# A change to a kernel

A Trainium2 kernel in raw Bass. Each change is traced through the code before it is run; then its result is given, and at the end why.

## The inputs

From the reference program:

~~~python
kernel_name = 'mk_pixart_seq_d4_seqx_r4_32abc5'
~~~

The reference program's inputs, by name, type and shape:

~~~text
x: float32 [16, 256, 256]
cond_1024: float32 [16, 256]
ctx_1024: float32 [16, 77, 256]
mask_BxS2_bf1: bool [16, 77]
mask_SxS_bk0: bool [256, 256]
L0_xcond_adaLN_W: float32 [256, 2304]
L0_xcond_adaLN_b: float32 [2304]
L0_xcond_norm1_w: float32 [256]
L0_xcond_qkv_W: float32 [256, 768]
L0_xcond_attn_out_W: float32 [256, 256]
L0_xcond_normc_w: float32 [256]
L0_xcond_cq_W: float32 [256, 256]
L0_xcond_ck_W: float32 [256, 256]
L0_xcond_cv_W: float32 [256, 256]
L0_xcond_co_W: float32 [256, 256]
L0_xcond_norm2_w: float32 [256]
L0_xcond_mlp_W1: float32 [256, 1024]
L0_xcond_mlp_b1: float32 [1024]
L0_xcond_mlp_W2: float32 [1024, 256]
L0_xcond_mlp_b2: float32 [256]
L1_xcond_Wq: float32 [256, 256]
L1_xcond_bq: float32 [256]
L1_xcond_Wkv: float32 [256, 512]
L1_xcond_bkv: float32 [512]
L1_xcond_Wp: float32 [256, 256]
L1_xcond_bp: float32 [256]
L1_xcond_Wss_q: float32 [256, 512]
L1_xcond_bss_q: float32 [512]
L1_xcond_Wss_kv: float32 [256, 512]
L1_xcond_bss_kv: float32 [512]
L2_xcond_W_mod: float32 [256, 1536]
L2_xcond_b_mod: float32 [1536]
L2_xcond_W_qkv: float32 [256, 768]
L2_xcond_b_qkv: float32 [768]
L2_xcond_W_proj: float32 [256, 256]
L2_xcond_b_proj: float32 [256]
L2_xcond_W_qc: float32 [256, 256]
L2_xcond_b_qc: float32 [256]
L2_xcond_W_kvc: float32 [256, 512]
L2_xcond_b_kvc: float32 [512]
L2_xcond_W_cproj: float32 [256, 256]
L2_xcond_b_cproj: float32 [256]
L2_xcond_W_mlp1: float32 [256, 1024]
L2_xcond_b_mlp1: float32 [1024]
L2_xcond_W_mlp2: float32 [1024, 256]
L2_xcond_b_mlp2: float32 [256]
L3_xcond_ln1_w: float32 [512, 256]
L3_xcond_ln1_b: float32 [512]
L3_xcond_ln2_w: float32 [512, 256]
L3_xcond_ln2_b: float32 [512]
L3_xcond_ln3_w: float32 [512, 256]
L3_xcond_ln3_b: float32 [512]
L3_xcond_qkv_w: float32 [768, 256]
L3_xcond_sa_out_w: float32 [256, 256]
L3_xcond_q_w: float32 [256, 256]
L3_xcond_k_w: float32 [256, 256]
L3_xcond_v_w: float32 [256, 256]
L3_xcond_ca_out_w: float32 [256, 256]
L3_xcond_ffn_w1: float32 [1024, 256]
L3_xcond_ffn_b1: float32 [1024]
L3_xcond_ffn_w2: float32 [256, 1024]
L3_xcond_ffn_b2: float32 [256]
~~~

## The kernel

This version passes the check below. Parts that the changes do not touch are left out, as marked.

~~~python
from contextlib import ExitStack
import concourse.bass as bass
from concourse import mybir
F32 = mybir.dt.float32
F32R = mybir.dt.float32r
BF16 = mybir.dt.bfloat16
U8 = mybir.dt.uint8
ALU = mybir.AluOpType
ACT = mybir.ActivationFunctionType
AX_X = mybir.AxisListType.X
P = 128
B, S, D = 16, 256, 256
H, HD = 16, 16
CTX = 77
CTXP = CTX + 1
FF = 4 * D
TC = S // P
FC = D // P
FFC = FF // P
# ... lines 20 to 26 stand in the diff
VW = 32
HG = P // VW
NG = H // HG
HALVES = 2
class Block:
    def __init__(self, kind, mod=None, rope=False, mask=False, gate=None, qkv_bias=False, out_bias=False,
                 ctx=None, ctx_mod=None, gelu=None):
        self.kind, self.mod, self.rope, self.mask, self.gate = kind, mod, rope, mask, gate
        self.qkv_bias, self.out_bias, self.ctx, self.ctx_mod, self.gelu = qkv_bias, out_bias, ctx, ctx_mod, gelu
# ... lines 36 to 40 left out
        self.all = blocks * PER_LOOP
        self.attn = [k for k, b in enumerate(self.all) if b.kind != "mlp"]
# ... lines 43 to 58 left out
N_MOD = 10
N_GATE = 5
def score_uses(blk):
    return PAIRS if blk.kind == "self" else PAIRS // 2
LAG = 0.0
def block_parts(layer, k):
    blk = layer.all[k]
# ... lines 66 to 72 stand in the diff
        middle = [("qkv", 0), ("stkQ", 0), ("stkQ", 1), ("S", 0), ("S", 1), ("stkQ", 2), ("stkQ", 3), ("mx", 0)]
        middle += [("S", 2), ("maxT", 0), ("S", 3), ("mx", 1), ("ST", 0), ("maxT", 1), ("ST", 1)]
    else:
        context = []
        middle = [("qkv", 0), ("qkv", 1)] + [(name, j) for j in range(2) for name in ("stkQ", "stkK")]
        middle += [("S", 0), ("S", 1), ("qkv", 2), ("stkQ", 2), ("stkK", 2), ("S", 2), ("S", 3), ("mx", 0), ("stkQ", 3), ("stkK", 3)]
        middle += [("S", 4), ("maxT", 0), ("S", 5), ("ST", 0), ("S", 6), ("ST", 1), ("S", 7), ("mx", 1), ("ST", 2), ("maxT", 1), ("ST", 3)]
    if blk.out_bias:
        middle.insert(middle.index(("S", 0)), ("xb", 0))
    if blk.kind == "cross":
# ... lines 83 to 89 stand in the diff
    for k, (context, entry, middle, last) in enumerate(parts):
        blk = layer.all[k]
        if k not in entered:
            out += entry[:-1] + context + entry[-1:]
        elif blk.kind != "cross":
            pass
        else:
            out += entry
# ... lines 98 to 101 left out
        if blk.kind == "self":
            norm, products, stacks = parts[k + 1][0][:2], parts[k + 1][0][2:3], parts[k + 1][0][3:]
# ... lines 104 to 110 left out
    blk = layer.all[k]
    n = score_uses(blk) // HALVES if blk.kind != "mlp" else 0
    entry = (k, "xT", 0)
# ... lines 114 to 127 left out
def weights(layer, k, name, j):
    blk = layer.all[k]
    whole = blk.kind == "self"
    mask = 0.5 if blk.mask else 0.0
    if name == "qkv":
        if whole and j == 2:
            return [("pe", 1.8), ("dve", 0.8) if blk.qkv_bias else ("act", 1.0)]
        return [("pe", 1.8), ("dve", 2.9 if blk.rope else 2.0 if blk.qkv_bias or not whole else 1.6)]
    return {"cp": [("act", 0.2)], "ln": [("dve", 1.2), ("pool", 0.7)], "nx": [("dve", 0.7)],
            "xT": [("pe", 0.5), ("act", 0.6 if blk.mod is None else 1.0)],
# ... lines 138 to 155 stand in the diff
        best = None
        for s in range(SLOTS):
            if not left[s]:
                continue
            k, name, j = left[s][0]
            if name == "ST" and owner not in (None, s):
                continue
            t = max([LAG * s] + [end[(s, *need)] + HOP for need in needs(layer, k, name, j)])
            ring = "gen" if name in GEN_STEPS else "score" if name in ("S", "ST") else None
            depth = GEN if ring == "gen" else 2
            if ring and len(rings[ring]) >= depth:
# ... lines 167 to 185 stand in the diff
def head_group(blk, u):
# ... lines 187 to 192 stand in the diff
GEN_STEPS = ("xT", "cT", "qkv", "stkQ", "stkK", "maxT", "oX", "atT", "out", "up", "down")
PROBS = 4
class Plan:
    def __init__(self, layer):
        self.layer, self.steps = layer, schedule(layer)
# ... lines 198 to 201 left out
        self.pv = {}
# ... lines 203 to 206 left out
        for step in self.steps:
# ... lines 208 to 221 left out
            if name == "W":
                for u in group_fills(layer.all[k], j):
                    reader[(k, s, "ST", u)] = len(self.weighed)
                self.weighed[step] = len(self.weighed)
                if j == 0:
                    self.pv[(k, s)] = len(self.pv)
        assert n_gen % depth == 0 and len(users) % 2 == 0 and len(fills) % PROBS == 0 and users[-2:] == ["ST", "ST"]
# ... lines 229 to 242 stand in the diff
        n += 1
    if blk.ctx == "norm":
        n += 2
    return n + HALVES + HALVES
def dit_stack(nc, a):
# ... lines 248 to 254 left out
    with keep:
        def sb(name, shape, dt=F32, stack=keep):
            return stack.enter_context(nc.sbuf_tensor(name, shape, dt))
        def sem(name):
            return keep.enter_context(nc.semaphore(name))
        score = [keep.enter_context(nc.psum_tensor(f"score{b}", [P, 2, 512], F32)) for b in range(2)]
        pv = keep.enter_context(nc.psum_tensor("pv", [P, NG // HALVES, S], F32))
        gen = [keep.enter_context(nc.psum_tensor(f"gen{b}", [P, 512], F32)) for b in range(GEN)]
        ident = sb("ident", [P, P])
# ... lines 264 to 334 left out
                    def link(ins):
                        links[0] += 1
                        ins.then_inc(pro_link, 1)
                        dve.wait_ge(pro_link, links[0])
# ... lines 339 to 418 left out
        krow = per_slot("krow", [1, 4, CTXP], BF16)
        kcol = per_slot("kcol", [CTX, 1])
        gate = per_slot("gate", [P, 3, D])
        qk_tok = per_slot("qk_tok", [P, TC, 2, H, 4, HD], F32R)
        q_stack = per_slot("q_stack", [P, PAIRS, S], F32R)
        k_stack = per_slot("k_stack", [P, PAIRS, 2, S], F32R)
        v_one = per_slot("v_one", [P, TC, H, VW])
        row_max = per_slot("row_max", [P, TC, H])
        max_tok = per_slot("max_tok", [P, TC, P], F32R)
        maxT = per_slot("maxT", [P, S], F32R)
        rsum = per_slot("rsum", [P, TC, H])
        at = xhat
        atT = xnT
        hT = per_slot("hT", [P, FFC, S])
        oT = hT
        delta = at
# ... lines 435 to 452 left out
        block_of = {"qkv": "self", "so": "self", "cq": "cross", "ckv": "cross", "co": "cross", "w1": "mlp", "w2": "mlp",
                    "b2": "mlp", "b1": "mlp"}
        out_bias = {"self": "so", "cross": "co", "mlp": "b2"}
        kinds = ["self", "cross", "mlp"]
        w_loaded = {kind: sem(f"w_loaded_{kind}") for kind in kinds}
        x_loaded = [sem(f"x_loaded{s}") for s in range(SLOTS)]
        ctx_loaded = [sem(f"ctx_loaded{s}") for s in range(SLOTS)]
# ... lines 460 to 466 stand in the diff
        rstd_ready = [sem(f"rstd_ready{s}") for s in range(SLOTS)]
        xhat_ready = [sem(f"xhat_ready{s}") for s in range(SLOTS)]
        c_var_ready = [sem(f"c_var_ready{s}") for s in range(SLOTS)]
        c_rstd_ready = [sem(f"c_rstd_ready{s}") for s in range(SLOTS)]
        chat_ready = [sem(f"chat_ready{s}") for s in range(SLOTS)]
        split_ready = [sem(f"split_ready{s}") for s in range(SLOTS)]
        max_tok_ready = [sem(f"max_tok_ready{s}") for s in range(SLOTS)]
        max_rows_ready = [sem(f"max_rows_ready{s}") for s in range(SLOTS)]
        gated = [sem(f"gated{s}") for s in range(SLOTS)]
        biased = [sem(f"biased{s}") for s in range(SLOTS)]
        gen_full = [sem(f"gen_full{b}") for b in range(GEN)]
        gen_moved = [sem(f"gen_moved{b}") for b in range(GEN)]
        score_full = [sem(f"score_full{b}") for b in range(2)]
        max_done = [sem(f"max_done{b}") for b in range(2)]
        exp_done = [sem(f"exp_done{b}") for b in range(2)]
        weighed = sem("weighed")
        pv_moved = sem("pv_moved")
        dve_link = sem("dve_link")
# ... lines 485 to 497 left out
        class Counts:
            def __init__(self, li, it):
                self.li, self.it, self.layer, self.plan = li, it, LAYERS[li], plans[li]
            def val(self, what, n):
                start = 1 if what in FROM_ONE else 0
                return self.it * self.plan.count[what] + (base[self.li][what] + n + start)
# ... lines 504 to 509 left out
            def first(self, k):
                return k % self.layer.nb == 0
            def cnorm(self, k):
# ... lines 513 to 515 left out
            def wait_normed(self, eng, k, s):
                eng.wait_ge(xhat_ready[s], self.val("block", k + 1))
            def attn(self, k):
                return self.layer.attn.index(k)
            def wait_moved(self, eng, step):
                b, n = self.plan.gen[step]
                eng.wait_ge(gen_moved[b], self.val(f"gen{b}", n + 1))
            def wait_filled(self, eng, step):
                b, n = self.plan.gen[step]
                eng.wait_ge(gen_full[b], self.val(f"gen{b}", n + 1))
                return gen[b], gen_moved[b]
            def wait_scores(self, eng, step):
                b, n_max, n_exp, _ = self.plan.score[step]
                eng.wait_ge(score_full[b], self.val("score", n_max + n_exp + 1))
                return b
        def gates_through(counts, k):
            before = sum(layer.gates > 0 for layer in LAYERS[0:counts.li])
# ... lines 533 to 538 stand in the diff
                def load_kind(li, kind):
                    if not weight_dmas(li, kind):
                        return
                    before = [j for j in range(li) if weight_dmas(j, kind)]
                    if before:
                        j = before[-1]
                        k = [b.kind for b in LAYERS[j].blocks].index(kind)
                        for s in range(SLOTS):
                            sp.wait_ge(x_ready[s], base[j]["block"] + (ROUNDS - 1) * LAYERS[j].nb + k + 1)
# ... lines 548 to 552 left out
                def load_ctx(s, seq):
                    sp.dma_start(ctx_in[s][:, :], a["ctx"][seq]).then_inc(ctx_loaded[s], 16)
                def load_gate(layer, s, seq):
                    src = gates_dram[seq, layer.gate0 * D:(layer.gate0 + layer.gates) * D].partition_broadcast(P)
                    sp.dma_start(gate[s][:, 0:layer.gates, :].rearrange("p g d -> p (g d)"), src).then_inc(gate_loaded[s], 16)
# ... lines 558 to 563 left out
                def serve(counts, k, s, name, j, final):
                    li, layer = counts.li, counts.layer
                    blk, seq, after = layer.all[k], counts.batch(k, s), counts.batch(k + layer.nb, s)
                    more = not final or k + layer.nb < len(layer.all)
                    if more and counts.first(k) and name == ("xb" if blk.out_bias else "out"):
                        if blk.out_bias:
                            sp.wait_ge(biased[s], counts.val("biased", counts.biased(k)))
                        else:
                            sp.wait_ge(x_ready[s], counts.val("block", k + 1))
                        load_x(li, s, after)
# ... lines 574 to 580 stand in the diff
                            load_gate(layer, s, after)
                for li, layer in enumerate(LAYERS):
                    start = blocks_before[li]
                    for s in range(SLOTS):
                        if li:
                            prev = LAYERS[li - 1]
                            last = blocks_before[li - 1] + (ROUNDS - 1) * prev.nb
                            sp.wait_ge(x_ready[s], last + 1)
# ... lines 589 to 592 left out
                    for s in range(SLOTS):
                        if li:
                            sp.wait_ge(x_ready[s], last + 1 + [b.kind for b in prev.blocks].index("cross"))
                        load_ctx(s, s)
                    for s in range(SLOTS):
                        if layer.gates:
                            if li:
                                sp.wait_ge(x_ready[s], start)
# ... lines 601 to 610 left out
                            serve(counts, *step, False)
                    counts = Counts(li, ITERS - 1)
                    for step in counts.plan.steps:
                        serve(counts, *step, True)
                for s in range(SLOTS):
# ... lines 616 to 622 stand in the diff
                    return gen[b], gen_full[b]
                def fill_scores(counts, step):
                    b, n_max, n_exp, before = counts.plan.score[step]
                    if before == "S":
                        pe.wait_ge(max_done[b], counts.val(f"max{b}", n_max))
                    else:
                        pe.wait_ge(exp_done[b], counts.val(f"exp{b}", n_exp))
                    return score[b], score_full[b]
                def project(out, xT, weight, cols):
                    for fc in range(FC):
                        mm = pe.matmul(out, xT[:, fc], weight[:, fc, cols], start=fc == 0, stop=fc == FC - 1)
                    return mm
                def transpose_tokens(counts, step, src):
                    buf, full = fill(counts, step)
                    for fc in range(FC):
                        for c in range(TC):
                            mm = pe.transpose(buf[:, fc * S + c * P:fc * S + c * P + P], src[:, c, fc * P:fc * P + P], ident[:, :])
                    mm.then_inc(full, 1)
                def transpose_ctx(counts, k, s, blk):
                    if blk.ctx == "norm":
                        pe.wait_ge(chat_ready[s], counts.val("cnorm", counts.cnorm(k)))
# ... lines 644 to 665 left out
                def stack(counts, k, s, blk, name, j):
# ... lines 667 to 679 left out
                    mm.then_inc(full, 1)
                def score_rows(counts, k, s, blk, u):
# ... lines 682 to 685 left out
                    buf, full = fill_scores(counts, (k, s, "S", u))
                    for c in range(TC):
                        q = slice(c * P, c * P + P)
                        if blk.kind == "self":
                            if blk.mask:
                                pe.matmul(buf[:, c, :], ident_bf[:, :], maskq[:, c, :].unsqueeze(1).to_broadcast([P, 2, S]), start=True, stop=False)
                            mm = pe.matmul(buf[:, c, :], q_stack[s][:, u, q], k_stack[s][:, u, :, :].rearrange("p t k -> p (t k)"),
                                           start=not blk.mask, stop=True)
                        else:
                            if blk.mask:
                                pe.matmul(buf[:, c, 0:4 * CTXP], ones_bf[:, :], krow[s][:, :, :].rearrange("p t k -> p (t k)"),
                                          start=True, stop=False, skip_group_check=True)
                            for i in range(2):
                                mm = pe.matmul(buf[:, c, 2 * i * CTXP:2 * (i + 1) * CTXP], q_stack[s][:, 2 * u + i, q],
                                               k_stack[s][:, 2 * u + i, :, 0:CTXP], start=not blk.mask, stop=True, skip_group_check=True)
                    mm.then_inc(full, 1)
# ... lines 702 to 708 stand in the diff
                        p, t = (heads * u + i) // 2, i % 2
                        if blk.kind == "self":
                            if blk.mask:
                                pe.matmul(buf[:, i, :], ident_bf[:, :], maskk[:, :, :].rearrange("p c q -> p (c q)"),
                                          start=True, stop=False, skip_group_check=True)
                            for kc in range(TC):
                                mm = pe.matmul(buf[:, i, kc * S:kc * S + S], k_stack[s][:, p, t, kc * P:kc * P + P], q_stack[s][:, p, :],
                                               start=not blk.mask, stop=True, skip_group_check=True)
                        else:
                            mm = pe.matmul(buf[0:CTX, i // 2, i % 2 * S:i % 2 * S + S], k_stack[s][:, p, t, 0:CTX], q_stack[s][:, p, :],
                                           start=True, stop=True, skip_group_check=True)
                    mm.then_inc(full, 1)
                def weigh(counts, k, s, blk, g):
                    keys, chunks = (P, TC) if blk.kind == "self" else (CTX, 1)
                    fills = group_fills(blk, g)
                    b, _, n_exp, _ = counts.plan.score[(k, s, "ST", fills[-1])]
                    pe.wait_ge(exp_done[b], counts.val(f"exp{b}", n_exp + 1))
                    if g == 0:
                        counts.wait_moved(pe, (k, s, "qkv", 2 if blk.kind == "self" else 1))
                    half, within = g // (NG // HALVES), g % (NG // HALVES)
                    if within == 0:
                        pe.wait_ge(pv_moved, counts.val("pv", HALVES * counts.plan.pv[(k, s)] + half))
                    for kc in range(chunks):
                        for i in range(HG):
                            per_fill = HG // len(fills)
                            pb, _ = counts.plan.probs[(k, s, "ST", fills[i // per_fill])]
                            mm = pe.matmul(pv[VW * i:VW * i + VW, within, :], v_one[s][0:keys, kc, HG * g + i, :],
                                           probs[pb][0:keys, i % per_fill * chunks + kc, :], start=kc == 0, stop=kc == chunks - 1,
                                           skip_group_check=True)
                    mm.then_inc(weighed, 1)
                def transpose_back(counts, k, s, h):
                    pe.wait_ge(pv_moved, counts.val("pv", HALVES * counts.plan.pv[(k, s)] + h + 1))
                    buf, full = fill(counts, (k, s, "oX", h))
                    per_half = NG // HALVES
                    for c in range(TC):
                        for i in range(per_half):
# ... lines 745 to 755 stand in the diff
                    buf, full = fill(counts, (k, s, "out", 0))
                    for c in range(TC):
                        mm = project(buf[:, c * D:c * D + D], atT[s][:, :, c * P:c * P + P], w["so" if blk.kind == "self" else "co"], slice(0, D))
                    mm.then_inc(full, 1)
                def mlp_up(counts, k, s, j):
                    if j == 0:
                        counts.wait_moved(pe, (k, s, "xT", 0))
                        pe.wait_ge(w_loaded["mlp"], loads_through["mlp"][counts.li])
                    buf, full = fill(counts, (k, s, "up", j))
                    for i in range(2):
                        col = (2 * j + i) * P
                        for fc in range(FC):
# ... lines 768 to 780 stand in the diff
                        counts = Counts(li, it)
                        for k, s, name, j in counts.plan.steps:
                            blk = counts.layer.all[k]
                            if name == "xT":
                                counts.wait_normed(pe, k, s)
                                transpose_tokens(counts, (k, s, name, j), xhat[s])
                            elif name == "cT":
# ... lines 788 to 794 left out
                            elif name == "maxT":
                                pe.wait_ge(max_tok_ready[s], counts.val("half", HALVES * counts.attn(k) + j + 1))
                                buf, full = fill(counts, (k, s, name, j))
                                for c in range(TC):
                                    mm = pe.transpose(buf[:, c * P:c * P + P], max_tok[s][:, c, :].bitcast(F32), ident[:, :])
                                mm.then_inc(full, 1)
                            elif name == "ST":
                                score_columns(counts, k, s, blk, j)
                            elif name == "W":
                                weigh(counts, k, s, blk, j)
# ... lines 805 to 820 stand in the diff
                        ins = act.activation(out[:, fc, :], buf[:, fc * stride:fc * stride + width], ACT.Identity,
                                             bias=mod[s][:, col + FC:col + FC + 1], scale=mod[s][:, col:col + 1])
                    ins.then_inc(moved, 1)
                for li, layer in enumerate(LAYERS):
                    with act.Fori(0, ITERS) as it:
                        counts = Counts(li, it)
                        for step in counts.plan.steps:
                            k, s, name, j = step
                            blk = counts.layer.all[k]
                            if name == "cp":
                                seq, width, col = counts.batch(k, s), layer.mods * 2 * FC, layer.mod0 * 2 * FC
                                act.copy(mod[s][:, 0:width], mod_all[:, seq, col:col + width]).then_inc(copies_done[s], 1)
                                if li == 0:
                                    act.copy(krow[s][:, :, 0:CTX], kbias_row[:, seq, :].unsqueeze(1).to_broadcast([1, 4, CTX])).then_inc(copies_done[s], 1)
                                    act.copy(kcol[s][:, :], kbias_col[:, bass.ds(seq, 1)]).then_inc(copies_done[s], 1)
                            elif name in ("xT", "cT") and (blk.mod if name == "xT" else blk.ctx_mod) is not None:
                                act.wait_ge(copies_done[s], counts.copies(k))
                                buf, moved = counts.wait_filled(act, step)
# ... lines 839 to 842 left out
                            elif name == "xT":
                                buf, moved = counts.wait_filled(act, step)
                                act.copy(xnT[s][:, :, :], buf[:, :].rearrange("p (f t) -> p f t", f=FC)).then_inc(moved, 1)
                            elif name == "cT":
                                buf, moved = counts.wait_filled(act, step)
                                act.copy(ctxT[s][:, :, :], buf[:, 0:FC * P].rearrange("p (f t) -> p f t", f=FC)[:, :, 0:CTX]).then_inc(moved, 1)
                            elif name == "qkv" and j == 2 and not blk.qkv_bias:
                                buf, moved = counts.wait_filled(act, step)
                                act.copy(v_one[s][:, :, :, 0:HD], buf[:, :].rearrange("p (c h d) -> p c h d", c=TC, h=H)).then_inc(moved, 1)
                            elif name == "stkQ":
                                buf, moved = counts.wait_filled(act, step)
                                act.copy(q_stack[s][:, 2 * j:2 * j + 2, :], buf[:, :].rearrange("p (i t) -> p i t", i=2)).then_inc(moved, 1)
                            elif name == "stkK":
                                buf, moved = counts.wait_filled(act, step)
                                n, width = (2, S) if blk.kind == "self" else (4, CTX)
                                src = buf[:, :].rearrange("p (i t) -> p i t", i=n)
                                for t in range(2):
# ... lines 860 to 865 stand in the diff
                                b = counts.wait_scores(act, step)
                                pb, n = counts.plan.probs[step]
                                act.wait_ge(weighed, counts.val("weighed", n))
                                keys = P if blk.kind == "self" else CTX
                                kbias = kcol[s][:, 0:1] if blk.mask and blk.kind == "cross" else 0.0
                                act.activation(probs[pb][0:keys, :, :], score[b][0:keys, :, :].rearrange("p a (r q) -> p (a r) q", r=2), ACT.Exp,
                                               bias=kbias, scale=SCALE).then_inc(exp_done[b], 1)
                            elif name == "pv":
                                per_half = NG // HALVES
                                act.wait_ge(weighed, counts.val("weighed", counts.plan.weighed[(k, s, "W", (j + 1) * per_half - 1)] + 1))
# ... lines 876 to 882 stand in the diff
                                buf, moved = counts.wait_filled(act, step)
                                for i in range(2):
                                    fn = ACT.Gelu_apprx_tanh if blk.gelu == "tanh" else ACT.Gelu
                                    ins = act.activation(hT[s][:, 2 * j + i, :], buf[:, i * S:i * S + S], fn, bias=b1[:, 2 * j + i:2 * j + i + 1])
                                ins.then_inc(moved, 1)
            @block.gpsimd
            def _(pool):
                def add_bias(counts, k, s, blk):
                    counts.wait_normed(pool, k, s)
                    old = x_in[s] if counts.first(k) else x[s]
# ... lines 893 to 895 left out
                    add = bias[out_bias[blk.kind]]
                    if blk.gate is not None:
                        pool.wait_ge(gate_loaded[s], gates_through(counts, k))
                        n = sum(b.gate is not None and b.out_bias for b in counts.layer.all[0:k + 1])
                        pool.tensor_tensor(gated_bias[s][:, :], add[:, :], gate[s][:, blk.gate, :], ALU.mult).then_inc(gated[s], 1)
# ... lines 901 to 906 stand in the diff
                        for k, s, name, j in counts.plan.steps:
                            blk = layer.all[k]
                            if name == "ln":
                                pool.wait_ge(var_ready[s], counts.val("block", k + 1))
                                pool.tensor_tensor(rstd[s][:, :], var_eps[s][:, :], minus_half[:, :], ALU.pow).then_inc(rstd_ready[s], 1)
                            elif name == "cn" and blk.ctx == "norm":
                                pool.wait_ge(c_var_ready[s], counts.val("cnorm", counts.cnorm(k)))
                                pool.tensor_tensor(c_rstd[s][:, :], c_var_eps[s][:, :], minus_half[0:CTX, 0:1], ALU.pow).then_inc(c_rstd_ready[s], 1)
                            elif name == "xb":
# ... lines 916 to 935 stand in the diff
                    dve.sem_inc(x_stored[s], 16)
                links = {"n": 0}
                splits = {}
                def link(counts, ins):
                    links["n"] += 1
                    ins.then_inc(dve_link, 1)
                    dve.wait_ge(dve_link, counts.val("link", links["n"]))
                def statistics(counts, k, s):
# ... lines 944 to 946 left out
                    else:
                        dve.wait_ge(x_ready[s], counts.val("block", k))
                    for c in range(TC):
                        ins = dve.bn_stats(stats[s][:, c, :], src[:, c, :])
                    link(counts, ins)
                    dve.memset(pause[:, :], 0.0)
                    for c in range(TC):
                        ins = dve.bn_aggr(mean_var[s][:, c, :], stats[s][:, c, :])
                    link(counts, ins)
                    dve.tensor_scalar(var_eps[s][:, :], mean_var[s][:, :, 1], counts.layer.eps, None, ALU.add).then_inc(var_ready[s], 1)
                def normalise(counts, k, s):
                    src = x_in[s] if counts.first(k) else x[s]
                    dve.wait_ge(rstd_ready[s], counts.val("block", k + 1))
# ... lines 960 to 1005 left out
                def inputs(counts, k, s, blk, j):
# ... lines 1007 to 1044 left out
                    elif blk.kind == "cross":
# ... lines 1046 to 1057 left out
                        else:
                            dve.tensor_copy(ck, src)
                            dve.tensor_copy(v_one[s][0:CTX, 0, :, 0:HD], v).then_inc(moved, 1)
# ... lines 1061 to 1070 left out
                def negate_maximum(counts, k, s, blk, h):
                    n, pairs = score_uses(blk) // HALVES, PAIRS // HALVES
                    b, n_max, _, _ = counts.plan.score[(k, s, "S", h * n + n - 1)]
                    dve.wait_ge(max_done[b], counts.val(f"max{b}", n_max + 1))
# ... lines 1075 to 1077 left out
                    link(counts, dve.tensor_scalar(high, src, -1.0, None, ALU.mult))
                    for c in range(TC):
                        ins = dve.scalar_tensor_tensor(out=low[:, c], in0=src[:, c], scalar=-1.0, in1=high[:, c].bitcast(F32),
                                                       op0=ALU.mult, op1=ALU.subtract)
                    ins.then_inc(max_tok_ready[s], 1)
                def spread_maximum(counts, k, s, h):
                    step = (k, s, "maxT", h)
# ... lines 1085 to 1096 stand in the diff
                    total = rsum[s][:, :, h * H // HALVES:(h + 1) * H // HALVES]
# ... lines 1098 to 1106 stand in the diff
                    else:
                        old = x_in[s] if counts.first(k) else x[s]
                        if counts.first(k):
# ... lines 1110 to 1121 stand in the diff
                        links["n"] = 0
                        splits.update({s: 0 for s in range(SLOTS)}, last=None)
                        for k, s, name, j in counts.plan.steps:
                            blk = counts.layer.all[k]
                            if name == "ln":
                                statistics(counts, k, s)
                            elif name == "nx":
# ... lines 1129 to 1133 left out
                            elif name == "S":
                                maximum(counts, k, s, blk, j)
                            elif name == "mx":
                                negate_maximum(counts, k, s, blk, j)
                            elif name == "maxT":
                                spread_maximum(counts, k, s, j)
# ... lines 1140 to 1146 stand in the diff
    import concourse.bacc as bacc
    from concourse.bass_utils import run_bass_kernel_spmd
    def get(name):
        return np.ascontiguousarray(inputs[name])
    def turned(name):
# ... lines 1152 to 1162 left out
    def part(v, i):
# ... lines 1164 to 1168 left out
    mask = np.asarray(inputs["mask_SxS_bk0"])
# ... lines 1170 to 1202 left out
~~~

## The check

Each version is built for the chip and then run in the instruction-level simulator with its race detector on. The run must end, and the outputs must be finite and agree with the reference within bounds. A version can fail by a data race, a semaphore race, a deadlock, NaN or inf, wrong values, a read of memory that it has not written, or a refusal by the build. The simulator fills memory that was never written with NaN and refuses most reads of bytes that still belong to an earlier tile.

## Change 1, to the kernel above

~~~diff
--- before.py
+++ after.py
@@ -20,7 +20,7 @@
 PAIRS = H // 2
 SLOTS = 2
 ROUNDS = B // SLOTS
-PER_LOOP = 2
+PER_LOOP = 4
 ITERS = ROUNDS // PER_LOOP
 SCALE = HD ** -0.5
 MASKED = 2.0 ** 120
@@ -66,7 +66,7 @@
     entry = [("cp", 0)] if k % layer.nb == 0 else []
     entry += [("ln", 0), ("nx", 0), ("xT", 0)]
     if blk.kind == "mlp":
-        return [], entry, [("up", 0), ("up", 1), ("xb", 0)] + [("up", j) for j in range(2, FFC // 2)], [("down", 0)]
+        return [], entry, [("up", 0), ("up", 1), ("xb", 0)] + [("up", j) for j in range(2, FFC // 2)], [("down", c) for c in range(TC)]
     n = score_uses(blk) // HALVES
     if blk.kind == "cross":
         context = [("cn", 0), ("cT", 0), ("qkv", 1)] + [("stkK", j) for j in range(2)]
@@ -83,7 +83,7 @@
         middle += [("W", 0), ("ST", 2), ("W", 1), ("pv", 0), ("ST", 3), ("W", 2), ("oX", 0), ("W", 3)]
     else:
         middle += [("W", 0), ("ST", 4), ("ST", 5), ("W", 1), ("pv", 0), ("ST", 6), ("oX", 0), ("W", 2), ("ST", 7), ("atT", 0), ("W", 3)]
-    return context, entry, middle, [("pv", 1)] + ([("atT", 0)] if blk.kind == "cross" else []) + [("oX", 1), ("atT", 1), ("out", 0)]
+    return context, entry, middle, [("pv", 1), ("oX", 1), ("atT", 1), ("out", 0)]
 def chain(layer):
     parts = [[[(k, *step) for step in part] for part in block_parts(layer, k)] for k in range(len(layer.all))]
     out, entered = [], set()
@@ -138,18 +138,21 @@
             "cn": [("dve", 1.8 if blk.ctx == "norm" else 0.0)], "cT": [("pe", 0.2), ("act", 0.3)],
             "stkQ": [("pe", 0.5), ("act", 0.5)], "stkK": [("pe", 0.5), ("act", 1.0)] if whole else [("pe", 0.3), ("act", 0.7)],
             "S": [("pe", 0.5 + mask), ("dve", 1.2)] if whole else [("pe", 0.4 + mask / 2), ("dve", 0.8)], "mx": [("dve", 0.4)],
-            "maxT": [("pe", 0.3), ("dve", 1.6)], "ST": [("pe", 0.5 + mask * whole), ("act", 1.0)], "W": [("pe", 1.1 if whole else 0.6)],
-            "pv": [("act", 0.6)], "oX": [("pe", 0.5), ("dve", 0.7)], "atT": [("pe", 0.3), ("act", 0.4)],
+            "maxT": [("pe", 0.3), ("dve", 1.0)], "ST": [("pe", 0.5 + mask * whole), ("act", 1.0)], "W": [("pe", 1.1 if whole else 0.6)],
+            "pv": [("act", 0.6)], "oX": [("pe", 0.5), ("dve", 0.7)], "atT": [("pe", 0.3), ("act", 0.4)] if whole else [("pe", 0.5), ("act", 0.6)],
             "out": [("pe", 1.8), ("dve", 0.7 if blk.gate is None else 1.3)], "xb": [("pool", 2.0)],
-            "up": [("pe", 1.8), ("act", 0.8)], "down": [("pe", 7.0), ("dve", 0.7 if blk.gate is None else 1.3)]}[name]
+            "up": [("pe", 1.8), ("act", 0.8)], "down": [("pe", 3.5), ("dve", 0.4 if blk.gate is None else 0.7)]}[name]
 HOP = 0.25
-PATIENCE = 0.1
+PATIENCE = 0.15
+TABLE = 1.3
+KEEP = 4.0
 GEN = 3
 def schedule(layer):
     left = [chain(layer) for _ in range(SLOTS)]
     free = {}
     end = {}
     rings = {"gen": [], "score": []}
+    table = None
     owner = None
     order = []
     while any(left):
@@ -167,19 +170,21 @@
                 t = max(t, rings[ring][-depth] + HOP)
             shares = weights(layer, k, name, j)
             begin = max(t, free.get(shares[0][0], 0.0))
-            rank = begin + PATIENCE * shares[0][1]
+            changes = name in ("ST", "up") and table not in (None, name)
+            rank = begin + PATIENCE * shares[0][1] + KEEP * changes
             if best is None or rank < best[0]:
-                best = (rank, begin, s, shares, ring)
-        _, begin, s, shares, ring = best
+                best = (rank, begin, s, shares, ring, changes)
+        _, begin, s, shares, ring, changes = best
         k, name, j = left[s].pop(0)
         t = begin
         for engine, share in shares:
-            t = max(t, free.get(engine, 0.0)) + share
+            t = max(t, free.get(engine, 0.0)) + share + (TABLE if changes and engine == "act" else 0.0)
             free[engine] = t
             t += HOP
         end[(s, k, name, j)] = t - HOP
         if ring:
             rings[ring].append(t - HOP)
+        table = name if name in ("ST", "up") else table
         owner = s if name == "ST" else None if (name, j) == ("pv", 1) else owner
         order.append((k, s, name, j))
     return order
@@ -187,6 +192,8 @@
     return u // 2 if blk.kind == "self" else u
 def group_complete(blk, u):
     return blk.kind == "cross" or u % 2 == 1
+def chunks_of(blk, h):
+    return [h] if blk.kind == "self" else list(range(FC))
 def group_fills(blk, g):
     return (2 * g, 2 * g + 1) if blk.kind == "self" else (g,)
 FROM_ONE = ("gen0", "gen1", "gen2", "max0", "max1", "exp0", "exp1", "weighed", "pv", "split")
@@ -229,14 +236,16 @@
         links = sum(links_of(layer, b) for b in layer.all) * SLOTS
         self.count = {**{f"gen{b}": n_gen // depth if b < depth else 0 for b in range(GEN)}, "max0": done["S", 0], "max1": done["S", 1], "exp0": done["ST", 0], "exp1": done["ST", 1],
                       "score": len(users) // 2, "weighed": len(self.weighed), "pv": HALVES * len(self.pv), "link": links, "block": len(layer.all),
-                      "attn": len(layer.attn), "half": HALVES * len(layer.attn), "split": 2 * len(layer.attn), "cnorm": sum(b.ctx == "norm" for b in layer.all),
+                      "attn": len(layer.attn), "half": HALVES * len(layer.attn), "rows": 2 * HALVES * len(layer.attn), "split": 2 * len(layer.attn), "cnorm": sum(b.ctx == "norm" for b in layer.all),
                       "copies": COPIES[layer.name] * PER_LOOP, "gated": sum(b.gate is not None and b.out_bias for b in layer.all),
                       "biased": sum(b.out_bias for b in layer.all)}
 COPIES = {"L0": 3, "L1": 1, "L2": 1, "L3": 1}
 def links_of(layer, blk):
-    n = 2 + (blk.gate is not None)
+    gated = blk.gate is not None
+    n = 2
     if blk.kind == "mlp":
-        return n
+        return n + TC * gated
+    n += gated
     parts = 2
     n += parts * ((1 if blk.rope else 0) + 1)
     if blk.rope and blk.kind == "cross":
@@ -460,7 +469,7 @@
         gate_loaded = [sem(f"gate_loaded{s}") for s in range(SLOTS)]
         x_stored = [sem(f"x_stored{s}") for s in range(SLOTS)]
         init_done = sem("init_done")
-        init_zeroed = sem("init_zeroed")
+        init_zeroed = [sem(f"init_zeroed{s}") for s in range(SLOTS)]
         copies_done = [sem(f"copies_done{s}") for s in range(SLOTS)]
         x_ready = [sem(f"x_ready{s}") for s in range(SLOTS)]
         var_ready = [sem(f"var_ready{s}") for s in range(SLOTS)]
@@ -533,6 +542,24 @@
             return counts.it * (16 * PER_LOOP) + 16 * (before * ROUNDS + k // counts.layer.nb + 1)
         def stored_before(counts, k):
             return counts.it * (16 * PER_LOOP) + 16 * (counts.li * ROUNDS + k // counts.layer.nb + 1)
+        def prepare(eng, s):
+            parts = qk_tok[s][:, :, :, :, :, :].bitcast(F32)
+            for c in range(TC):
+                eng.memset(parts[:, c, :, :, 0, :], 0.0)
+            eng.memset(k_stack[s][:, :, :, :].bitcast(F32), 0.0)
+            eng.memset(max_tok[s][:, :, :].bitcast(F32), 0.0)
+            eng.memset(krow[s][:, :, :], 0.0)
+            eng.memset(v_one[s][:, :, :, :], 0.0).then_inc(init_zeroed[s], 1)
+            eng.wait_ge(init_zeroed[s], 1)
+            eng.memset(v_one[s][:, :, :, HD:HD + 1], 1.0)
+            for p in range(PAIRS):
+                for part in range(2):
+                    ins = eng.memset(parts[:, :, 1, 2 * p:2 * p + 2, 0, part * PAIRS + p], 1.0)
+            ins.then_inc(init_done, 1)
+        def max_rows(s, h, t):
+            rows, pairs = slice(64 * t, 64 * t + 2 * PAIRS), PAIRS // HALVES
+            return (q_stack[s][rows, h * pairs:(h + 1) * pairs, :],
+                    maxT[s][rows, :].bitcast(F32).unsqueeze(1).to_broadcast([2 * PAIRS, pairs, S]))
         with nc.Block() as block:
             @block.sync
             def _(sp):
@@ -574,7 +601,7 @@
                     if more and blk.kind == "cross" and (name, j) == ("qkv", 1):
                         sp.wait_ge(split_ready[s], counts.val("split", 2 * counts.attn(k) + 1))
                         load_ctx(s, after)
-                    if counts.first(k + 1) and name in ("out", "down"):
+                    if counts.first(k + 1) and (name, j) in (("out", 0), ("down", TC - 1)):
                         sp.wait_ge(x_ready[s], counts.val("block", k + 1))
                         store_x(li, s, seq)
                         if more and layer.gates:
@@ -616,7 +643,7 @@
                     sp.wait_ge(x_stored[s], 16 * (len(LAYERS) * ROUNDS + 1))
             @block.tensor
             def _(pe):
-                pe.wait_ge(init_done, 1)
+                pe.wait_ge(init_done, SLOTS)
                 def fill(counts, step):
                     b, n = counts.plan.gen[step]
                     pe.wait_ge(gen_moved[b], counts.val(f"gen{b}", n))
@@ -702,7 +729,7 @@
                 def score_columns(counts, k, s, blk, u):
                     n = score_uses(blk) // HALVES
                     if u % n == 0:
-                        pe.wait_ge(max_rows_ready[s], counts.val("half", HALVES * counts.attn(k) + u // n + 1))
+                        pe.wait_ge(max_rows_ready[s], counts.val("rows", 2 * (HALVES * counts.attn(k) + u // n + 1)))
                     buf, full = fill_scores(counts, (k, s, "ST", u))
                     heads = 2 if blk.kind == "self" else 4
                     for i in range(heads):
@@ -745,11 +772,13 @@
                             at_col = (c * per_half + i) * P
                             mm = pe.transpose(buf[:, at_col:at_col + P], oT[s][:, h * per_half + i, c * P:c * P + P], ident[:, :])
                     mm.then_inc(full, 1)
-                def transpose_output(counts, k, s, h):
+                def transpose_output(counts, k, s, blk, h):
                     counts.wait_moved(pe, (k, s, "oX", h))
                     buf, full = fill(counts, (k, s, "atT", h))
-                    for c in range(TC):
-                        mm = pe.transpose(buf[:, c * P:c * P + P], at[s][:, c, h * P:h * P + P], ident[:, :])
+                    for i, fc in enumerate(chunks_of(blk, h)):
+                        for c in range(TC):
+                            at_col = i * S + c * P
+                            mm = pe.transpose(buf[:, at_col:at_col + P], at[s][:, c, fc * P:fc * P + P], ident[:, :])
                     mm.then_inc(full, 1)
                 def project_out(counts, k, s, blk):
                     counts.wait_moved(pe, (k, s, "atT", HALVES - 1))
@@ -768,13 +797,11 @@
                             mm = pe.matmul(buf[:, i * S:i * S + S], w["w1"][:, fc, col:col + P], xnT[s][:, fc, :],
                                            start=fc == 0, stop=fc == FC - 1)
                     mm.then_inc(full, 1)
-                def mlp_down(counts, k, s):
+                def mlp_down(counts, k, s, c):
                     counts.wait_moved(pe, (k, s, "up", FFC // 2 - 1))
-                    buf, full = fill(counts, (k, s, "down", 0))
-                    for c in range(TC):
-                        for j in range(FFC):
-                            mm = pe.matmul(buf[:, c * D:c * D + D], hT[s][:, j, c * P:c * P + P], w["w2"][:, j, :],
-                                           start=j == 0, stop=j == FFC - 1)
+                    buf, full = fill(counts, (k, s, "down", c))
+                    for j in range(FFC):
+                        mm = pe.matmul(buf[:, 0:D], hT[s][:, j, c * P:c * P + P], w["w2"][:, j, :], start=j == 0, stop=j == FFC - 1)
                     mm.then_inc(full, 1)
                 for li in range(len(LAYERS)):
                     with pe.Fori(0, ITERS) as it:
@@ -805,16 +832,16 @@
                             elif name == "oX":
                                 transpose_back(counts, k, s, j)
                             elif name == "atT":
-                                transpose_output(counts, k, s, j)
+                                transpose_output(counts, k, s, blk, j)
                             elif name == "out":
                                 project_out(counts, k, s, blk)
                             elif name == "up":
                                 mlp_up(counts, k, s, j)
                             elif name == "down":
-                                mlp_down(counts, k, s)
+                                mlp_down(counts, k, s, j)
             @block.scalar
             def _(act):
-                act.wait_ge(init_done, 1)
+                act.wait_ge(init_done, SLOTS)
                 def modulated(counts, out, buf, s, pair, width, stride, moved):
                     for fc in range(FC):
                         col = (pair * 2) * FC + fc
@@ -860,6 +887,9 @@
                                     half = slice(64 * t, 64 * t + 64)
                                     ins = act.copy(k_stack[s][half, n * j:n * j + n, t, 0:width], src[half, :, 0:width])
                                 ins.then_inc(moved, 1)
+                            elif name == "maxT":
+                                counts.wait_moved(act, step)
+                                act.copy(*max_rows(s, j, 1)).then_inc(max_rows_ready[s], 1)
                             elif name == "ST":
                                 if blk.mask and blk.kind == "cross" and j == 0:
                                     act.wait_ge(copies_done[s], counts.copies(k))
@@ -876,7 +906,8 @@
                                 act.copy(oT[s][:, j * per_half:(j + 1) * per_half, :], pv[:, :, :]).then_inc(pv_moved, 1)
                             elif name == "atT":
                                 buf, moved = counts.wait_filled(act, step)
-                                act.copy(atT[s][:, j, :], buf[:, 0:S]).then_inc(moved, 1)
+                                chunks = chunks_of(blk, j)
+                                act.copy(atT[s][:, chunks[0]:chunks[-1] + 1, :], buf[:, 0:len(chunks) * S].rearrange("p (f t) -> p f t", t=S)).then_inc(moved, 1)
                             elif name == "up":
                                 if j == 0:
                                     act.wait_ge(w_loaded["mlp"], loads_through["mlp"][li])
@@ -901,6 +932,7 @@
                         pool.wait_ge(gated[s], counts.val("gated", n))
                         add = gated_bias[s]
                     pool.tensor_tensor(x[s][:, :, :], old[:, :, :], add[:, :].unsqueeze(1).to_broadcast([P, TC, D]), ALU.add).then_inc(biased[s], 1)
+                prepare(pool, 1)
                 for li, layer in enumerate(LAYERS):
                     with pool.Fori(0, ITERS) as it:
                         counts = Counts(li, it)
@@ -916,20 +948,7 @@
                                 add_bias(counts, k, s, blk)
             @block.vector
             def _(dve):
-                for s in range(SLOTS):
-                    dve.memset(qk_tok[s][:, :, :, :, :, :].bitcast(F32), 0.0)
-                    dve.memset(k_stack[s][:, :, :, :].bitcast(F32), 0.0)
-                    dve.memset(max_tok[s][:, :, :].bitcast(F32), 0.0)
-                    dve.memset(krow[s][:, :, :], 0.0)
-                    dve.memset(v_one[s][:, :, :, :], 0.0).then_inc(init_zeroed, 1)
-                dve.wait_ge(init_zeroed, SLOTS)
-                for s in range(SLOTS):
-                    dve.memset(v_one[s][:, :, :, HD:HD + 1], 1.0)
-                    sel = qk_tok[s][:, :, :, :, :, :].bitcast(F32)
-                    for p in range(PAIRS):
-                        for part in range(2):
-                            ins = dve.memset(sel[:, :, 1, 2 * p:2 * p + 2, 0, part * PAIRS + p], 1.0)
-                ins.then_inc(init_done, 1)
+                prepare(dve, 0)
                 for signal in gen_full + gen_moved + max_done + exp_done + split_ready + [weighed, pv_moved]:
                     dve.sem_inc(signal, 1)
                 for s in range(SLOTS):
@@ -1085,12 +1104,7 @@
                     buf, moved = counts.wait_filled(dve, step)
                     dve.tensor_copy(maxT[s][:, :], buf[:, 0:S]).then_inc(moved, 1)
                     counts.wait_moved(dve, step)
-                    pairs = PAIRS // HALVES
-                    for t in range(2):
-                        rows = slice(64 * t, 64 * t + 2 * PAIRS)
-                        ins = dve.tensor_copy(q_stack[s][rows, h * pairs:(h + 1) * pairs, :],
-                                              maxT[s][rows, :].bitcast(F32).unsqueeze(1).to_broadcast([2 * PAIRS, pairs, S]))
-                    ins.then_inc(max_rows_ready[s], 1)
+                    dve.tensor_copy(*max_rows(s, h, 0)).then_inc(max_rows_ready[s], 1)
                 def divide(counts, k, s, h):
                     buf, moved = counts.wait_filled(dve, (k, s, "oX", h))
                     heads = buf[:, :].rearrange("p (c h v) -> p c h v", c=TC, v=VW)
@@ -1098,9 +1112,13 @@
                     link(counts, dve.reciprocal(total, heads[:, :, :, HD]))
                     dve.tensor_tensor(at[s][:, :, h * P:h * P + P].rearrange("p c (h d) -> p c h d", d=HD), heads[:, :, :, 0:HD],
                                       total.unsqueeze(3).to_broadcast([P, TC, H // HALVES, HD]), ALU.mult).then_inc(moved, 1)
-                def residual(counts, k, s, blk):
-                    buf, moved = counts.wait_filled(dve, (k, s, "down" if blk.kind == "mlp" else "out", 0))
-                    src = buf[:, :].rearrange("p (c d) -> p c d", c=TC)
+                def residual(counts, k, s, blk, step):
+                    buf, moved = counts.wait_filled(dve, step)
+                    if blk.kind == "mlp":
+                        c = step[3]
+                        n, chunks, src = 1, slice(c, c + 1), buf[:, 0:D].unsqueeze(1)
+                    else:
+                        n, chunks, src = TC, slice(0, TC), buf[:, :].rearrange("p (c d) -> p c d", c=TC)
                     if blk.out_bias:
                         dve.wait_ge(biased[s], counts.val("biased", counts.biased(k)))
                         old = x[s]
@@ -1110,12 +1128,12 @@
                             dve.wait_ge(x_stored[s], stored_before(counts, k))
                     if blk.gate is not None:
                         dve.wait_ge(gate_loaded[s], gates_through(counts, k))
-                        link(counts, dve.tensor_tensor(delta[s][:, :, :], src, gate[s][:, blk.gate, :].unsqueeze(1).to_broadcast([P, TC, D]), ALU.mult))
-                        src = delta[s][:, :, :]
-                    ins = dve.tensor_tensor(x[s][:, :, :], src, old[:, :, :], ALU.add)
-                    ins.then_inc(moved, 1)
-                    counts.wait_moved(dve, (k, s, "down" if blk.kind == "mlp" else "out", 0))
-                    dve.sem_inc(x_ready[s], 1)
+                        link(counts, dve.tensor_tensor(delta[s][:, chunks, :], src, gate[s][:, blk.gate, :].unsqueeze(1).to_broadcast([P, n, D]), ALU.mult))
+                        src = delta[s][:, chunks, :]
+                    dve.tensor_tensor(x[s][:, chunks, :], src, old[:, chunks, :], ALU.add).then_inc(moved, 1)
+                    if chunks.stop == TC:
+                        counts.wait_moved(dve, step)
+                        dve.sem_inc(x_ready[s], 1)
                 for li in range(len(LAYERS)):
                     with dve.Fori(0, ITERS) as it:
                         counts = Counts(li, it)
@@ -1140,7 +1158,7 @@
                             elif name == "oX":
                                 divide(counts, k, s, j)
                             elif name in ("out", "down"):
-                                residual(counts, k, s, blk)
+                                residual(counts, k, s, blk, (k, s, name, j))
                         assert links["n"] == counts.plan.count["link"], (li, links["n"], counts.plan.count["link"])
 def kernel(**inputs):
     import numpy as np
~~~

### Trace

1. The hunks in order:
- `PER_LOOP` goes 2 to 4, so `ITERS` goes 4 to 2.
- mlp `last` becomes two `down` steps. Cross loses `("atT", 0)`.
- The scheduler gets new weights, `TABLE`, `KEEP` and `table`.
- `chunks_of` is new. Plan gains the count `"rows"`.
- `links_of` counts `TC` links for a gated mlp.
- `init_zeroed` becomes one semaphore per slot.
- `prepare` runs slot 0 on DVE and slot 1 on Pool. It clears only part 0 of `qk_tok`.
- `max_rows` is split between DVE (t=0) and ACT (t=1).
- The sync engine stores on `("down", TC - 1)`.
- PE and ACT wait `init_done` for 2.
- `transpose_output`, `mlp_down`, the ACT `atT` copy and `residual` are reshaped.

2. Ring arithmetic. Gen steps per block:
- self: xT 1, qkv 3, stkQ 4, stkK 4, maxT 2, oX 2, atT 2, out 1 = 19.
- cross: 1 + cT 1 + qkv 2 + stkQ 4 + stkK 2 + maxT 2 + oX 2 + atT 1 + out 1 = 16.
- mlp: 1 + up 4 + down 2 = 7.

The sum is 42, as before (19+17+6), and 42 is divisible by 3. For a self, cross, mlp layer with PER_LOOP 4 and two slots, score users are 8*(16+8)=192, even, and ST fills are 8*(8+4)=96, divisible by 4. Of the build assertion, `users[-2:]` remains. The slot that owns ST last runs all its ST steps after the other slot's `("pv", 1)`, and its own S steps precede its last two ST, so the users end ST, ST.

3. Does the new ranking allow a deadlock? It picks only between heads of the two chains, and every engine walks the same `plan.steps`. A wait in a step names that step or an earlier one of `plan.steps`. Probs reuse: self ST 4 reuses the probs of ST 0, and `("W", 0)` stands before `("ST", 4)`. The owner rule is untouched, so another slot's ST comes after all W steps of the former owner. Rank changes cost, not legality. `needs` is left out. It would matter only if it named cross `atT` 0, which the printed lines do not show.

4. `max_rows_ready` now has two incrementers. Could DVE's h=0 and h=1 supply the 2 without ACT's h=0? PE waits `counts.val("rows", 2 * (HALVES * counts.attn(k) + u // n + 1))`: 2 at h=0, 4 at h=1, then 6. DVE's h=1 copy needs the `gen_full` of PE's maxT 1. In self, `("ST", 0)` stands before `("maxT", 1)` in the list, and in cross too (`("ST", 0), ("maxT", 1)`). PE's ST 0 has waited for 2 before it issues maxT 1, so at that point only the h=0 pair can have counted. The following block's maxT 0 comes after ST 4 (self) or ST 2 (cross), which waited for 4. Each pair closes before the next opens.

5. The same chain answers the write after read on `maxT[s]`. DVE's next `dve.tensor_copy(maxT[s][:, :], buf[:, 0:S])` follows a PE transpose that follows the wait including ACT's read. ACT's read of the new data follows `counts.wait_moved(act, step)`, which DVE's copy increments. ACT writes `q_stack` partitions 64 to 79 and DVE 0 to 15, disjoint with legal starts. PE's S reads of that half finished before `mx` (through `max_done`), hence before maxT. ACT's own stkQ copy was waited on by PE before S.

6. `"rows"` per loop is 2*2*attention blocks, two increments for each of two halves. `base` is built in left-out lines. It has to hold the new key, and nothing printed contradicts that.

7. `prepare` on Pool: does any engine touch slot 1 before it is done? PE and ACT wait `init_done` for `SLOTS`, one increment from each call, so 2 needs both. DVE has no such wait, but its writes to `qk_tok[1]`, `v_one[1]` and `max_tok[1]` follow a `gen_full` or `score_full` raised by PE after its wait. Inside the call, the ones on `v_one` and `parts` follow `eng.wait_ge(init_zeroed[s], 1)`, attached to the last clearing memset. The Trainium skill says Pool instructions are not a barrier between Q7 cores, yet memsets keep each core on its own partitions, so both clears and ones stay core-local, and completion needs every core. All operands are SBUF, so Pool may write them.

8. `qk_tok` parts 1 to 3 are no longer cleared. Are they all written before the stacks read them? Each head has 4 parts of 16, giving 64 rows. Part 0 holds the selectors in K and the maximum rows in Q; `max_rows` covers rows 64t to 64t+15, exactly part 0. The remaining three fit a high/low three-product split. The writers in `inputs` and the reads in `stack` are left out. Cross K has only 77 rows, but self precedes it and its K covers 128 rows in both chunks. No printed line leaves a part unwritten, and this remains the least visible point.

9. Cross `atT`: step (k, s, "atT", 1) transposes fc 0 and 1 into columns 0, 128, 256, 384 of one 2 KiB bank. ACT copies `buf[:, 0:512]` as [P,2,256] to `atT[s][:, 0:2, :]`. PE waits only for oX 1's move. Both halves come from DVE, a strict FIFO, and oX 0's divide is earlier; the kernel already puts one link on the last of two `bn_stats`. `project_out` waits `atT` index 1, which exists. Self keeps chunk [h] at columns 0 to 255. The overwritten `xnT` was last read by the q projection, earlier on PE.

10. mlp down: c=0 and c=1 take separate gen banks, 8 matmuls into 0:256, first one with start. `residual` for c=0 has chunks 0:1, stop 1, no `x_ready`. For c=1, stop 2: it waits its own move and increments once, so `"block"` stays right. `delta` chunks differ. The operands are [P,1,256] on every side. Links: statistics 2, gate 2, equal to `n + TC * gated`.

11. The sync engine stores at down 1, where `x_ready` reaches block k+1; at down 0 it would wait on a later step, and it no longer serves there. `load_gate` follows that wait, after both gate reads. `hT` is overwritten by the next `pv` only after PE has passed down 1.

12. PER_LOOP 4: `stored_before`, `gates_through` and `copies` scale by PER_LOOP, and the `"score"` and gen counts by plan. `more` prefetches from k + nb, reaching into the next trip for the last round. In a self, cross, mlp layer the total increments are unchanged, apart from rows and the extra mlp links.

13. Weighing: no certain fault was found. The riskiest access is ACT's read of `maxT` beside DVE's next write, closed by `pe.wait_ge(max_rows_ready[s], counts.val("rows", ...))` before the next maxT transpose. What remains is an unwritten `qk_tok` part in left-out lines, which would bring NaN, or a hidden build assertion. The forecast is a pass.

Verdict before the run: it passes the check (chance of passing: 87 in 100).

### Result

The version passed the check.

## Why change 1 passed

A near version failed with a data race:

~~~text
RaceCondition: Serialization hazard (Pool instruction with Q7 core 4 writing SBUF partitions 64-79 then Pool instruction with Q7 core 0 writing SBUF partitions 64-79): the earlier instruction is Pool instruction #6 and engine Pool is only synchronized with Pool instructions through #4 when the current instruction issues; two Q7 cores both reading, or both writing, the same 16 SBUF partitions at the same time can corrupt data and hang the Pool engine (seen on trn2 hardware). Make the Pool engine wait for the earlier instruction's completion before it issues the current one.
Earlier instruction:
[cut]
~~~

From that version to this one:

~~~diff
--- before.py
+++ after.py
@@ -145,4 +145,6 @@
 HOP = 0.25
 PATIENCE = 0.15
+TABLE = 1.3
+KEEP = 4.0
 GEN = 3
 def schedule(layer):
@@ -151,4 +153,5 @@
     end = {}
     rings = {"gen": [], "score": []}
+    table = None
     owner = None
     order = []
@@ -168,12 +171,13 @@
             shares = weights(layer, k, name, j)
             begin = max(t, free.get(shares[0][0], 0.0))
-            rank = begin + PATIENCE * shares[0][1]
+            changes = name in ("ST", "up") and table not in (None, name)
+            rank = begin + PATIENCE * shares[0][1] + KEEP * changes
             if best is None or rank < best[0]:
-                best = (rank, begin, s, shares, ring)
-        _, begin, s, shares, ring = best
+                best = (rank, begin, s, shares, ring, changes)
+        _, begin, s, shares, ring, changes = best
         k, name, j = left[s].pop(0)
         t = begin
         for engine, share in shares:
-            t = max(t, free.get(engine, 0.0)) + share
+            t = max(t, free.get(engine, 0.0)) + share + (TABLE if changes and engine == "act" else 0.0)
             free[engine] = t
             t += HOP
@@ -181,4 +185,5 @@
         if ring:
             rings[ring].append(t - HOP)
+        table = name if name in ("ST", "up") else table
         owner = s if name == "ST" else None if (name, j) == ("pv", 1) else owner
         order.append((k, s, name, j))
@@ -542,7 +547,5 @@
             for c in range(TC):
                 eng.memset(parts[:, c, :, :, 0, :], 0.0)
-            for t in range(2):
-                eng.memset(k_stack[s][64 * (1 - t):64 * (1 - t) + 64, :, t, :].bitcast(F32), 0.0)
-            eng.memset(k_stack[s][:, :, :, CTX:CTXP].bitcast(F32), 0.0)
+            eng.memset(k_stack[s][:, :, :, :].bitcast(F32), 0.0)
             eng.memset(max_tok[s][:, :, :].bitcast(F32), 0.0)
             eng.memset(krow[s][:, :, :], 0.0)
~~~

The place most likely to break was `prepare(pool, 1)`. It issues clearing memsets back to back on Pool, and the first wait is `eng.wait_ge(init_zeroed[s], 1)`, after all of them. The message states the rule: two Q7 cores both writing the same 16 partitions, with no completion wait between, is a hazard. Cores are counted from the operand's start partition.

`eng.memset(k_stack[s][:, :, :, :].bitcast(F32), 0.0)` keeps this right. It starts at partition 0, as does every other memset in `prepare`, `krow` with its single partition included. So core 4 serves partitions 64-79 in each full-height memset, and no core meets another's share.

The near version had `k_stack[s][64 * (1 - t):64 * (1 - t) + 64, :, t, :]`. At t=0 it starts at partition 64, so core 0 writes 64-79. The full-height memset before it, `parts[:, c, :, :, 0, :]`, has core 4 there. The message names exactly these cores and partitions, with Pool synchronized only through #4 while the earlier instruction is #6. That #6 is the second `parts` memset is likely; the message cuts its listing. The scheduler lines also differ between the versions, but no Pool memset depends on them. The simulator pass settles nothing about the chip.

The trace in hindsight. The forecast was right. Step 7 decided it: it cited the warning that Pool instructions are not a barrier between Q7 cores and closed it with "memsets keep each core on its own partitions". That holds only because every operand in `prepare` starts at partition 0. The step never checked the starts, and the same sentence would have passed the near version. 

Steps 6 and 8 rested on left-out lines (`base`, the writers of `qk_tok`), and step 3 on the unseen `needs`. Step 9 leaned partly on existing `bn_stats` practice. The pass settles, for the simulator, the doubts about the `"rows"` base, an unwritten `qk_tok` part and a hidden build assertion.

To carry over. When memsets move to Pool or change their slices there, compare the start partitions of consecutive instructions that write the same partitions with no completion wait between them, since the Q7 cores are counted from each operand's start.
